# A change to a kernel

A Trainium2 kernel in raw Bass. Each change is traced through the code before it is run; then its result is given, and at the end why.

## The inputs

The reference program's inputs, by name, type and shape:

~~~text
dense_ctx: float32 [1024, 16]
ids: int32 [1024, 39]
tbl_0: float32 [1000, 16]
tbl_1: float32 [1250, 16]
tbl_2: float32 [1250, 16]
tbl_3: float32 [125000, 16]
tbl_4: float32 [12500, 16]
tbl_5: float32 [1000, 16]
tbl_6: float32 [125000, 16]
tbl_7: float32 [1250, 16]
tbl_8: float32 [125000, 16]
tbl_9: float32 [1000, 16]
tbl_10: float32 [12500, 16]
tbl_11: float32 [12500, 16]
tbl_12: float32 [125000, 16]
tbl_13: float32 [1000, 16]
tbl_14: float32 [125000, 16]
tbl_15: float32 [1250, 16]
tbl_16: float32 [12500, 16]
tbl_17: float32 [1000, 16]
tbl_18: float32 [1250, 16]
tbl_19: float32 [1000, 16]
tbl_20: float32 [1250, 16]
tbl_21: float32 [1000, 16]
tbl_22: float32 [125000, 16]
tbl_23: float32 [125000, 16]
tbl_24: float32 [1250, 16]
tbl_25: float32 [12500, 16]
tbl_26: float32 [1250, 16]
tbl_27: float32 [1000, 16]
tbl_28: float32 [1250, 16]
tbl_29: float32 [1000, 16]
tbl_30: float32 [1000, 16]
tbl_31: float32 [125000, 16]
tbl_32: float32 [1000, 16]
tbl_33: float32 [125000, 16]
tbl_34: float32 [1250, 16]
tbl_35: float32 [125000, 16]
tbl_36: float32 [12500, 16]
tbl_37: float32 [125000, 16]
tbl_38: float32 [1000, 16]
W_top1: float32 [272, 512]
b_top1: float32 [512]
W_top2: float32 [512, 256]
b_top2: float32 [256]
W_top3: float32 [256, 1]
L0_rec_w0: float32 [39, 39, 128]
L0_rec_w1: float32 [39, 64, 128]
L0_rec_w2: float32 [39, 64, 128]
L0_rec_b0: float32 [128]
L0_rec_b1: float32 [128]
L0_rec_b2: float32 [128]
~~~

## The kernel

This version passes the check below. Parts that the changes do not touch are left out, as marked.

~~~python
from contextlib import ExitStack
import concourse.bass as bass
from concourse import mybir
F32 = mybir.dt.float32
F32R = mybir.dt.float32r
BF16 = mybir.dt.bfloat16
I32 = mybir.dt.int32
ALU = mybir.AluOpType
ACT = mybir.ActivationFunctionType
AX_X = mybir.AxisListType.X
P = 128
FIELDS = 39
DIM = 16
SHIFTS = FIELDS // 2 + 1
SPC = P // FIELDS
ROWS0 = SPC * FIELDS
CHUNKS0 = -(-SHIFTS // SPC)
XROWS = FIELDS + CHUNKS0 * SPC - 1
UNITS = 128
HALF = UNITS // 2
CHUNKS = (FIELDS + 1) // 2
N = 512
DPT = N // P
TPB = DIM // DPT
PAIRS = CHUNKS // 2
PAIRS0 = -(-CHUNKS0 // 2)
KINDS = {1: "UPVPUPVPVP", 0: "UUUU", 2: "UUVUPUVPVP"}
ORDER = (1, 0, 2)
EARLY_OUT = (0, 2, 3) + (4,) * PAIRS
SPLITS = {layer: len(kinds) - kinds.count("U") for layer, kinds in KINDS.items()}
PE_ORDER = {1: (0, 1, 2, 3, 4, 5, 6, 7, 8, 9), 2: (0, 1, 2, 3, 4, 5, 6, 7, 8, 9)}
WHOLE_SLOTS = 6
SPLIT_SLOTS = 4
GATHERS_AFTER = {1: (0, 1, 0, 0, 8), 2: (2, 2, 2)}
GATHERS_EARLY = (20, 10, 9)
GATHERS_OF_TILE = (10, 10, 11, 8)
D2_AFTER = 6
XT_AFTER = 3
X1_AFTER = 2
TRANSPOSES_AFTER = 1
TILES_IN_PART_01 = 3
TILES_IN_PART_2 = 2
DEFER = 2
LOADS = 5
CPL = CHUNKS // LOADS
TWICE = 2
EMB_AFTER = 6
D0_AFTER = 4
AHEAD = 2
WARM_UP = 10
SMALL_RUNS = ((0, 3), (17, 22), (26, 31))
SMALL = tuple(f for start, stop in SMALL_RUNS for f in range(start, stop))
TABLE_ROWS = 125
TERMS = 3
IDS_PER_BANK = 4
FIRST_WARM_UP = 24
TABLES_OF_ACT = 4
FILL_UP = 10
GATHER_GROUPS = (12, 12, 8, 7)
class Tile:
    def __init__(self, first, turn=None):
        self.first, self.turn = first, turn
    def plus(self, n):
        return Tile(self.first + n, self.turn)
    def count(self, each, offset=0):
        fixed = each * self.first + offset
        return fixed if self.turn is None else self.turn * (each * TPB) + fixed
    def blocks(self, each=1, offset=0):
        fixed = each * (self.first // TPB) + offset
        return fixed if self.turn is None else self.turn * each + fixed
    def visits(self, ring, each=1, offset=0):
        fixed = each * (self.first // ring) + offset
        return fixed if self.turn is None else self.turn * (each * TPB // ring) + fixed
def wait(eng, semaphore, value):
    if not isinstance(value, int) or value > 0:
        eng.wait_ge(semaphore, value)
def build_kernel(nc, dense_ctx, ids, tables, W_top1, b_top1, W_top2, b_top2, W_top3,
                 w0, w1, w2, b0, b1, b2, y):
    B = ids.shape[0]
    BLOCKS = B // P
    TILES = BLOCKS * TPB
    CTX = dense_ctx.shape[1]
# ... lines 83 to 86 left out
    TURNS = (TILES - 2 * AHEAD) // TPB
    WEIGHT_LOADS = 12
    assert all(kinds[-1] != "U" for layer, kinds in KINDS.items() if layer)
    x_rows = nc.dram_tensor("x_rows", (TILES, XROWS, N), F32, kind="Internal").ap()
    w0_k = nc.dram_tensor("w0_k", (FIELDS, XROWS, UNITS), F32, kind="Internal").ap()
    w0_h = nc.dram_tensor("w0_h", (XROWS, FIELDS, UNITS), F32, kind="Internal").ap()
    with ExitStack() as ctx:
        def sb(name, shape, dt=F32):
            return ctx.enter_context(nc.sbuf_tensor(name, shape, dt))
        def bank(name):
            return ctx.enter_context(nc.psum_tensor(name, [P, N], F32))
        def sem(name):
            return ctx.enter_context(nc.semaphore(name))
        ident = sb("ident", [P, P])
# ... lines 101 to 105 left out
        def runs(places):
            found = []
            for n, (layer, c) in enumerate(places):
                if c == CHUNKS - 1:
                    continue
                if found and (layer, c) == (found[-1][1], found[-1][2] + found[-1][3]):
                    found[-1][3] += 1
                else:
                    found.append([n, layer, c, 1])
            return found
        w_whole = sb("w_whole", [P, len(whole_chunks), UNITS])
        w_head = sb("w_head", [P, len(split_chunks), UNITS], F32R)
        w_rest = sb("w_rest", [P, len(split_chunks), UNITS], F32R)
        bias = sb("bias", [P, 3])
        bias_t1 = sb("bias_t1", [P, M1])
        bias_t2 = sb("bias_t2", [P, M2])
        wt3 = sb("wt3", [P, M2])
        ctx_rows = sb("ctx_rows", [P, BLOCKS, CTX])
        idx_next = sb("idx_next", [P, FIELDS], I32)
        idx = sb("idx", [P, FIELDS], I32)
        gathered = sb("gathered", [P, FIELDS, DIM])
        emb = sb("emb", [P, SPC, FIELDS * DIM])
        xt_and_ctx = sb("xt_and_ctx", [HALF + CTX, 2, N])
        xt = xt_and_ctx[0:FIELDS]
        ctx_t = xt_and_ctx[HALF:HALF + CTX].rearrange("p a n -> p (a n)")
        x_shift = sb("x_shift", [P, CHUNKS0, N])
        ring = x_shift[0:FIELDS, 3, 0:XROWS]
        selector = x_shift[0:FIELDS, 1:3, :].rearrange("p c n -> p (c n)")[:, 0:CHUNKS0 * ROWS0]
        selector = selector.rearrange("p (c q) -> p c q", q=ROWS0)
        x_rep = sb("x_rep", [P, LOADS + TWICE, CPL, N])
        whole = sb("whole", [P, WHOLE_SLOTS, 2, N])
        head = sb("head", [P, SPLIT_SLOTS, 2, N], F32R)
        rest = sb("rest", [P, SPLIT_SLOTS, 2, N], F32R)
        w0a, w0b = (whole[:, slot].rearrange("p a n -> p (a n)")[:, 0:CHUNKS0 * UNITS]
                    .rearrange("p (c s) -> p c s", s=UNITS) for slot in range(2))
# ... lines 141 to 147 left out
        at = [0]
        def in_x_rep(rows, size, first=0):
            at[0] += size
            return flat[first:first + rows, at[0] - size:at[0]]
# ... lines 152 to 176 left out
        x0_bank = [bank("x0_even"), bank("x0_odd")]
        x12_banks = ctx.enter_context(nc.psum_tensor("x12_banks", [P, 2, N], F32))
        x1_bank, x2_bank = x12_banks[:, 0, :], x12_banks[:, 1, :]
        whole_psum = ctx.enter_context(nc.psum_tensor("whole_psum", [P, 2, N], F32))
# ... lines 181 to 205 left out
        s_ident0 = sem("ident_zeroed")
        s_ident = sem("ident_ready")
        s_ring = sem("ring_ready")
        s_first = sem("first_rows_copied")
        s_select = sem("first_shift_selected")
        s_ids0 = sem("first_ids_loaded")
        s_ids = sem("next_ids_loaded")
        s_idx = sem("idx_ready")
        s_gather = [sem(f"gather_landed_{g}") for g in range(len(GATHER_GROUPS))]
        s_emb = sem("emb_ready")
        s_x0 = sem("x0_transposed")
        s_xt = sem("xt_ready")
        s_stored = sem("x_rows_stored")
        s_shift = sem("x_shift_loaded")
        s_rep = [sem(f"x_rep_loaded_{g}") for g in range(LOADS + TWICE)]
        s_prod = sem("products_made")
        s_head = sem("heads_made")
        s_rest_p = sem("rests_made_by_pool")
        s_rest_v = sem("rests_made_by_vector")
        s_used = sem("products_used")
        s_split_h = sem("weight_heads_made")
        s_split = sem("weights_split")
        s_wt = sem("top_weights_loaded")
        s_zero = sem("ctx_terms_zeroed")
        s_wheads = sem("ctx_weight_heads_made")
# ... lines 231 to 245 left out
        s_out = sem("y_stored")
        def before(t, layer, j, kinds="UPV"):
            def among(which, upto=None):
                return sum(kind in kinds for kind in KINDS[which][:upto])
            here = among(layer, j)
            if t.turn is None and t.first < 0:
                return here
            last = t.turn is None and t.first == TILES - 1
            for which in ORDER[:ORDER.index(layer)]:
                if not (which == 0 and last):
                    here += among(which)
            return t.count(sum(among(which) for which in ORDER), among(0) + here)
        def number(t, layer, j, kinds):
            return before(Tile(t.first), layer, j, kinds)
        def rep_place(t, g):
            return g + LOADS if g < TWICE and t.first % 2 else g
        def wait_rep(eng, t, g):
            loads = 48 if g == LOADS - 1 else 32
            eng.wait_ge(s_rep[rep_place(t, g)], t.visits(2, loads, loads) if g < TWICE else t.count(loads, loads))
# ... lines 265 to 267 left out
        def earlier(t, layer, j, kinds, back):
            now = run_order.index((t.first, layer, j))
            found = [x for x in run_order[:now] if KINDS[x[1]][x[2]] in kinds]
            if len(found) < back:
                return None
            step, layer, j = found[-back]
            return Tile(step, t.turn), layer, j
        def kind_of(product):
            return KINDS[product[1]][product[2]]
        def wait_used(eng, product):
            t, layer, j = product
            place = j if layer == 0 else PE_ORDER[layer].index(j)
            eng.wait_ge(s_used, before(t, layer, 0) + place + 1)
        def wait_rest(eng, product):
            kind = kind_of(product)
            eng.wait_ge(s_rest_p if kind == "P" else s_rest_v, before(*product, kind) + 1)
        def split_slot(product):
            return number(*product, "PV") % SPLIT_SLOTS
        in_period = TPB * sum(kind in "UP" for kinds in KINDS.values() for kind in kinds)
        def ring_place(product):
            return number(*product, "UP") % in_period % WHOLE_SLOTS
        place_of = {(step, layer, j): ring_place((Tile(step), layer, j)) for step, layer, j in run_order
                    if KINDS[layer][j] in "UP"}
        def before_in_place(t, layer, j):
            now = run_order.index((t.first, layer, j))
            found = [x for x in run_order[:now] if place_of.get(x) == place_of[t.first, layer, j]]
            if not found:
                return None
            step, layer, j = found[-1]
            return Tile(step, t.turn), layer, j
        def whole_slot(product):
            return whole[:, ring_place(product)]
        def stage(t, layer):
            if t.turn is None and t.first < 0:
                return 0
            last = t.turn is None and t.first == TILES - 1
            return t.count(3, {1: 1, 0: 2, 2: 3}[layer] - (1 if last and layer == 2 else 0))
        def z_of(t, layer):
            return z[stage(Tile(t.first), layer) % 2]
        group_of = [g for g, size in enumerate(GATHER_GROUPS) for _ in range(size)]
        def wait_gathers(eng, t, groups):
            for g in groups:
                first = GATHER_GROUPS[g] - sum(group_of[f] == g for f in SMALL)
                eng.wait_ge(s_gather[g], t.blocks(16 * GATHER_GROUPS[g], 16 * first))
        def repeated(g):
            return CPL - (g == LOADS - 1)
        def by_two(g):
            return [[0, HALF], [2 * N, repeated(g)], [1, N]]
        def source(row, first, pattern):
            return bass.AP(tensor=row.tensor, offset=row.offset + first * N, ap=pattern)
        def steps(eng, body, turns=TURNS):
            for t in range(-AHEAD, LOOP0):
                body(Tile(t))
            with eng.Fori(0, turns) as turn:
                for k in range(TPB):
                    body(Tile(LOOP0 + k, turn))
            for t in range(LOOP0 + turns * TPB, TILES):
                body(Tile(t))
        def has_layers12(t):
            return t.turn is not None or t.first >= 0
        def has_layer0(t):
            return t.turn is not None or -1 <= t.first < TILES - 1
        def has_transposes(t):
            return t.turn is not None or t.first < TILES - AHEAD
        mlp_jobs = [(1, 0, m) for m in range(M1)] + [(2, 0, m) for m in range(M2)]
        mlp_jobs += [(1, 1, m) for m in range(M1)] + [(2, 1, m) for m in range(M2)] + [(3, 1, 0)]
        mlp_jobs.insert(M1 + M2 + 2, (3, 0, 0))
        assert B == 2 * N
        early_jobs = M1
        def mlp_bank(n):
            return mlp[2 + n % 2] if n < early_jobs else mlp[n % len(mlp)]
        small_groups = []
        for start, stop in SMALL_RUNS:
            for f in range(start, stop):
                i = SMALL.index(f)
# ... lines 343 to 345 left out
        def load_tables(eng, which):
            for i in which:
                eng.dma_start(small_table[:, before_small[i]:before_small[i + 1], :],
                              tables[SMALL[i]].rearrange("(p c) d -> p c d", p=TABLE_ROWS)).then_inc(s_table, 16)
        def is_first(t):
            return t.turn is None and t.first == 0
        def is_last(t):
            return t.turn is None and t.first == TILES - 1
        block = ctx.enter_context(nc.Block())
        @block.sync
        def _(sp):
# ... lines 357 to 359 left out
            def load_indices(t):
                copied = t.plus(1).blocks(1, 1)
                if t.first % TPB == TPB - 1 and (t.turn is not None or copied + 1 < BLOCKS):
                    sp.wait_ge(s_idx, copied)
                    rows = by_block[copied + 1] if t.turn is None else by_block[bass.ds(copied + 1, 1)]
                    sp.dma_start(idx_next[:], rows).then_inc(s_ids, 16)
            sp.dma_start(w0_k[:, 0:FIELDS, :], w0).then_inc(s_w0_ext, 16)
            sp.dma_start(w0_k[:, FIELDS:, :], w0[:, 0:XROWS - FIELDS, :]).then_inc(s_w0_ext, 16)
            sp.dma_start(w0_h[0:FIELDS, :, :], w0).then_inc(s_w0_ext, 16)
            sp.dma_start(w0_h[FIELDS:, :, :], w0[0:XROWS - FIELDS, :, :]).then_inc(s_w0_ext, 16)
            load_tables(sp, range(TABLES_OF_ACT, len(SMALL)))
            sp.dma_start(ctx_rows[:], dense_ctx.rearrange("(b p) c -> p b c", p=P)).then_inc(s_ctx_rows, 16)
# ... lines 372 to 387 left out
            for layer, w in ((1, w1), (2, w2)):
                rows = w.rearrange("h k s -> (h k) s")
                sp.dma_start(w_loaded[layer][:, 0:CHUNKS - 1, :],
                             rows[0:whole_rows].rearrange("(c p) s -> p c s", p=P)).then_inc(s_w, 16)
                for half in range(2):
                    sp.dma_start(w_loaded[layer][half * HALF:(half + 1) * HALF, CHUNKS - 1, :],
                                 rows[whole_rows:]).then_inc(s_w, 16)
            for n, b in enumerate((b0, b1, b2)):
                sp.dma_start(bias[:, n:n + 1], b.rearrange("(s a) -> s a", a=1)).then_inc(s_w, 16)
# ... lines 397 to 400 left out
            sp.dma_start(wt3[:], W_top3.rearrange("(c p) a -> p (c a)", p=P),
                         allow_slow_non_contiguous=True).then_inc(s_w, 16)
            def load_rep(t, groups):
                nxt = t.plus(1)
                row = x_rows[nxt.count(1)] if nxt.turn is None else x_rows[bass.ds(nxt.count(1), 1)]
                for g in groups:
                    user = t.plus(-1) if g < TWICE else t
                    if user.turn is not None or user.first >= 0:
                        sp.wait_ge(s_prod, before(user, 2, (g + 1) * (CPL // 2)))
                    elif t.first == 0 and g == 0:
                        sp.wait_ge(s_split, 1)
                    place = rep_place(nxt, g)
                    sp.dma_start(x_rep[0:HALF, place, 0:repeated(g)],
                                 source(row, 2 * CPL * g, by_two(g))).then_inc(s_rep[place], 16)
                    if g == LOADS - 1:
                        sp.dma_start(x_rep[:, place, CPL - 1, :],
                                     source(row, FIELDS - 1, [[0, P], [1, N]])).then_inc(s_rep[place], 16)
            def body(t):
                first = has_layer0(t) and not has_layers12(t)
                if has_layer0(t) and not first:
                    load_rep(t, range(TWICE))
                load_indices(t)
                if has_transposes(t):
                    nxt = t.plus(AHEAD)
                    row = x_rows[nxt.count(1)] if nxt.turn is None else x_rows[bass.ds(nxt.count(1), 1)]
                    wait(sp, s_xt, nxt.count(1, 1))
                    now = xt[:, nxt.first % 2, :]
                    sp.dma_start(source(row, 0, [[N, FIELDS], [1, N]]), now).then_inc(s_stored, 16)
                    if not first and has_layer0(t):
                        sp.wait_ge(s_prod, before(t, 0, PAIRS0))
                    sp.dma_start(source(row, FIELDS, [[N, XROWS - FIELDS], [1, N]]),
                                 now[0:XROWS - FIELDS, :]).then_inc(s_stored, 16)
                    if first:
                        load_rep(t, range(LOADS))
                        sp.wait_ge(s_prod, before(t, 0, PAIRS0))
                    wait(sp, s_stored, nxt.count(32, 32))
                    for r in range(SPC if has_layer0(t) else 0):
                        src = source(row, r, [[N, FIELDS], [SPC * N, CHUNKS0], [1, N]])
                        sp.dma_start(x_shift[FIELDS * r:FIELDS * (r + 1), :, :], src).then_inc(s_shift, 16)
                if has_layer0(t) and not first:
                    load_rep(t, range(TWICE, LOADS))
            steps(sp, body, TURNS - 2)
            sp.wait_ge(s_prod, before(Tile(TILES - 2), 2, PAIRS))
            sp.dma_start(wt1, W_top1[0:2 * P].rearrange("(c p) m -> p c m", p=P)).then_inc(s_wt, 16)
            sp.dma_start(wt1c, W_top1[2 * P:]).then_inc(s_wt, 16)
            sp.dma_start(wt2, W_top2.rearrange("(c p) m -> p c m", p=P)).then_inc(s_wt, 16)
            sp.wait_ge(s_w0_load, 16 * 2 * SPC)
            sp.wait_ge(s_out, 16)
        @block.gpsimd
        def _(pool):
            def copy_indices():
                nc.gpsimd.tensor_copy(idx[:], idx_next[:]).then_inc(s_idx, 1)
            def gather(f):
                nc.gpsimd.indirect_dma_start(
                    gathered[:, f, :], None, tables[f],
                    bass.IndirectOffsetOnAxis(ap=idx[:, f:f + 1], axis=0)).then_inc(s_gather[group_of[f]], 16)
            def rests(t, layer, fields, refill=None):
                split = [j for j, kind in enumerate(KINDS[layer]) if kind == "P"]
                for n, j in enumerate(split):
                    product = t, layer, j
                    if refill is not None and j == split[-2]:
                        pool.wait_ge(s_emb, refill)
                        pool.wait_ge(s_ids, refill * 16)
                    if refill is not None and j == split[-1]:
                        pool.wait_ge(s_idx, refill)
                    pool.wait_ge(s_head, before(t, layer, j, "PV") + 1)
                    nc.gpsimd.tensor_tensor(rest[:, split_slot(product)], whole_slot(product),
                                            head[:, split_slot(product)].bitcast(F32),
# ... lines 469 to 479 left out
            nc.gpsimd.affine_select(out=ident[:], in_=ident[:], compare_op=ALU.not_equal, fill=1.0,
                                    base=0, pattern=[[-1, P]], channel_multiplier=1).then_inc(s_ident, 1)
            for each in row_kinds:
                at = sum(row_kinds[:row_kinds.index(each)])
# ... lines 484 to 497 left out
            def body(t):
                if not has_layers12(t):
                    return
                ahead = t.plus(AHEAD)
                k = ahead.first % TPB
                refill = None
                if t.turn is None and t.first < LOOP0:
                    fields = early[:GATHERS_EARLY[1 + t.first]]
                    del early[:GATHERS_EARLY[1 + t.first]]
                elif t.turn is None and ahead.blocks(1, 1) >= BLOCKS:
                    fields = []
                else:
                    first = sum(GATHERS_OF_TILE[:k])
                    fields = list(range(first, first + GATHERS_OF_TILE[k]))
                    if k == 0:
                        refill = ahead.blocks(1, 1)
                rests(t, 1, fields, refill)
                rests(t, 2, fields)
            steps(pool, body, TURNS - 1)
        @block.scalar
        def _(act):
            load_tables(act, range(TABLES_OF_ACT))
            act.wait_ge(s_ctx_t, 1)
            for half in range(B // N):
                nc.scalar.copy(ctx_t[:, half * N:(half + 1) * N], mlp[half][0:CTX, :]).then_inc(s_ctx, 1)
            act.wait_ge(s_table, 16 * len(SMALL))
            nc.scalar.copy(table_terms[:, :, 0, :], small_table).then_inc(s_high, 1)
            act.wait_ge(s_left, 1)
            nc.scalar.copy(table_terms[:, :, 1, :], small_left).then_inc(s_mid, 1)
            act.wait_ge(s_w, 16 * WEIGHT_LOADS)
            for layer in (1, 2):
                n = split_chunks.index((layer, CHUNKS - 1))
# ... lines 530 to 532 left out
            for n, layer, c, count in runs(split_chunks):
                mm = nc.scalar.copy(w_head[:, n:n + count, :], w_loaded[layer][:, c:c + count, :])
            mm.then_inc(s_split_h, 1)
            def relu(out, z_rows, b):
                return nc.scalar.activation(out, z_rows, ACT.Relu, bias=b)
            def relu_by_sample(direct, t, z_rows, b):
                d = t.first % TPB * DPT
                return relu(direct[:, :, d:d + DPT].rearrange("p b d -> p d b"),
                            z_rows.rearrange("p (d b) -> p d b", d=DPT), b)
            def mlp_out(n):
                layer, half, m = mlp_jobs[n]
                full = mlp_bank(n)
                act.wait_ge(s_mm, n + 1)
                if layer == 1:
                    relu(h1[half][:, m, :], full, bias_t1[:, m:m + 1]).then_inc(s_act, 1)
                elif layer == 2:
                    relu(h2[:, m, half * N:(half + 1) * N], full, bias_t2[:, m:m + 1]).then_inc(s_act, 1)
                else:
                    nc.scalar.copy(y_row[:, half * N:(half + 1) * N], full[0:1, :]).then_inc(s_act, 1)
            def load_odd_rows(t, groups):
                nxt = t.plus(1)
                row = x_rows[nxt.count(1)] if nxt.turn is None else x_rows[bass.ds(nxt.count(1), 1)]
                act.wait_ge(s_stored, nxt.count(32, 32))
                for g in groups:
                    user = t.plus(-1) if g < TWICE else t
                    if user.turn is not None or user.first >= 0:
                        act.wait_ge(s_prod, before(user, 2, (g + 1) * (CPL // 2)))
                    place = rep_place(nxt, g)
                    act.dma_start(x_rep[HALF:P, place, 0:repeated(g)],
                                  source(row, 2 * CPL * g + 1, by_two(g))).then_inc(s_rep[place], 16)
            def heads(t, layer, upto=None, start=0, loads={}):
                split = [j for j, kind in enumerate(KINDS[layer]) if kind != "U"]
                for j in split[start:upto]:
                    product = t, layer, j
                    act.wait_ge(s_prod, before(t, layer, j) + 1)
                    last = earlier(t, layer, j, "PV", SPLIT_SLOTS)
                    if last is not None:
                        wait_used(act, last)
                    src = whole_slot(product) if kind_of(product) == "P" else whole_psum[:]
                    nc.scalar.copy(head[:, split_slot(product)], src).then_inc(s_head, 1)
                    if j in loads:
                        load_odd_rows(t, loads[j])
            def out_layer2(t):
                act.wait_ge(s_used, before(t, 2, PAIRS))
                if t.first % TPB == 0:
                    wait(act, s_part2, t.blocks())
                elif t.first % TPB == TILES_IN_PART_2:
                    wait(act, s_sum2, t.blocks())
                relu_by_sample(direct2, t, z_of(t, 2)[:], bias[:, 2:3]).then_inc(s_d2, 1)
            def spread(t):
                wait_gathers(act, t, range(len(GATHER_GROUPS)))
                if is_first(t):
                    act.wait_ge(s_small, len(small_groups))
                wait(act, s_x0, t.count(1))
                nc.scalar.copy(emb[:], gathered[:].rearrange("p f d -> p (f d)").unsqueeze(1)
                               .to_broadcast([P, SPC, FIELDS * DIM])).then_inc(s_emb, 1)
            def next_block_starts(t):
                first = t.plus(AHEAD + 1)
                return first.first % TPB == 0 and (first.turn is not None or first.first < TILES)
            def transposed(t):
                nxt = t.plus(AHEAD)
                act.wait_ge(s_x0, nxt.count(1, 1))
                wait(act, s_stored, nxt.count(32, -32))
                nc.scalar.copy(xt[:, nxt.first % 2, :],
                               x0_bank[nxt.first % 2][0:FIELDS, :]).then_inc(s_xt, 1)
            def wait_direct01(t):
                if t.first % TPB == 0:
                    wait(act, s_part01, t.blocks())
                elif t.first % TPB == TILES_IN_PART_01:
                    wait(act, s_sum01, t.blocks())
            def out_layer1(t):
                zz = z_of(t, 1)
                act.wait_ge(s_used, before(t, 1, PAIRS))
                relu(x2_bank[0:HALF, :], zz[0:HALF, :], bias[0:HALF, 1:2]).then_inc(s_x2, 1)
                relu(x2_bank[HALF:P, :], zz[0:HALF, :], bias[0:HALF, 1:2]).then_inc(s_x2, 1)
                wait_direct01(t)
                relu_by_sample(direct01[HALF:P], t, zz[HALF:P, :], bias[HALF:P, 1:2]).then_inc(s_d01, 1)
            def next_x1(t):
                zz = z_of(t, 0)
                act.wait_ge(s_used, before(t, 0, PAIRS0))
                relu(x1_bank[0:HALF, :], zz[0:HALF, :], bias[0:HALF, 0:1]).then_inc(s_x1, 1)
                relu(x1_bank[HALF:P, :], zz[0:HALF, :], bias[0:HALF, 0:1]).then_inc(s_x1, 1)
            def next_direct(t):
                nxt = t.plus(1)
                wait_direct01(nxt)
                relu_by_sample(direct01[0:HALF], nxt, z_of(t, 0)[HALF:P, :], bias[HALF:P, 0:1]).then_inc(s_d01, 1)
            def body(t):
                if not has_layers12(t):
                    if not has_layer0(t):
                        spread(Tile(0))
                    if has_transposes(t):
                        transposed(t)
                    if not has_layer0(t):
                        nc.scalar.copy(x_shift[0:ROWS0, 0, :], x0_bank[0][0:ROWS0, :]).then_inc(s_first, 1)
                    else:
                        load_odd_rows(t, range(LOADS))
                        next_x1(t)
                        next_direct(t)
                    return
                for n in range(SPLITS[1] + 1):
                    if n == D2_AFTER and (t.turn is not None or t.first > 0):
                        out_layer2(t.plus(-1))
                    if n == XT_AFTER and has_transposes(t):
                        transposed(t)
                    heads(t, 1, start=n, upto=n + 1, loads={1: [0], 2: [1]} if has_layer0(t) else {})
                out_layer1(t)
                for n in range(SPLITS[2] + 1):
                    if n == X1_AFTER and has_layer0(t):
                        next_x1(t)
                    if n == EMB_AFTER and next_block_starts(t):
                        spread(t.plus(AHEAD + 1))
                    if n == D0_AFTER and has_layer0(t):
                        next_direct(t)
                    if is_last(t):
                        for job in range(EARLY_OUT[n], EARLY_OUT[n + 1]):
                            mlp_out(job)
                    heads(t, 2, start=n, upto=n + 1, loads={6: [2], 7: [3], 9: [4]} if has_layer0(t) else {})
            steps(act, body, TURNS - 1)
            out_layer2(Tile(TILES - 1))
            for n in range(early_jobs, len(mlp_jobs)):
                mlp_out(n)
            act.wait_ge(s_act, len(mlp_jobs))
            act.dma_start(y.rearrange("b a -> a b"), y_row).then_inc(s_out, 16)
            act.wait_ge(s_out, 16)
        @block.vector
        def _(dve):
            nc.vector.memset(ident[:], 0.0).then_inc(s_ident0, 1)
            for w in (w0a, w0b):
                nc.vector.memset(w, 0.0).then_inc(s_w0_zero, 1)
            dve.wait_ge(s_ids0, 16)
            nc.vector.tensor_copy(ids_f, idx[:]).then_inc(s_ids_f, 1)
            dve.wait_ge(s_row_ids, len(row_kinds))
            for i, each in enumerate(rows_of):
                at = sum(row_kinds[:row_kinds.index(each)])
                dve.wait_ge(s_ids_bank, min(i // IDS_PER_BANK * IDS_PER_BANK + IDS_PER_BANK, len(SMALL)))
                nc.vector.tensor_tensor(
                    onehots[:, before_small[i]:before_small[i + 1], :],
# ... lines 670 to 675 left out
            dve.wait_ge(s_ident, 1)
            nc.vector.tensor_copy(ring[:, 0:FIELDS], ident[0:FIELDS, 0:FIELDS]).then_inc(s_ring, 1)
            nc.vector.tensor_copy(ring[:, FIELDS:XROWS], ident[0:FIELDS, 0:XROWS - FIELDS]).then_inc(s_ring, 1)
            dve.wait_ge(s_ring, 2)
            windows = bass.AP(tensor=ring[:].tensor, offset=ring[:].offset,
# ... lines 681 to 690 left out
            def split_ctx(half):
                now = ctx_t[:, half * N:(half + 1) * N]
                dve.wait_ge(s_ctx, 2)
                if half:
                    dve.wait_ge(s_mm, M1)
                for rows in (low, high):
                    nc.vector.tensor_copy(ctx_terms[rows, :], now).then_inc(s_cheads, 1)
                dve.wait_ge(s_cheads, 2 * (half + 1))
                nc.vector.tensor_tensor(ctx_terms[middle, :], now, ctx_terms[high, :].bitcast(F32),
                                        ALU.subtract).then_inc(s_crest, 1)
# ... lines 701 to 724 left out
            def product(t, layer, j, xk, x0, rows):
                now = t, layer, j
                if kind_of(now) == "V":
                    out = whole_psum
                    last = earlier(t, layer, j, "V", 1)
                    if last is not None:
                        wait_rest(dve, last)
                else:
                    out = whole_slot(now)
                    last = before_in_place(t, layer, j)
                    if last is not None and kind_of(last) == "U":
                        wait_used(dve, last)
                    elif last is not None:
                        wait_rest(dve, last)
                width = x0.shape[1]
                nc.vector.tensor_tensor(out[0:rows, 0:width, :],
                                        xk[0:rows, :].unsqueeze(1).to_broadcast([rows, width, N]),
                                        x0, ALU.mult).then_inc(s_prod, 1)
            def split_top_weights():
                dve.wait_ge(s_wt, 48)
                dve.wait_ge(s_zero, 2)
                for rows in (low, middle, high):
                    nc.vector.tensor_copy(wt1c_terms[rows, :], wt1c).then_inc(s_wheads, 1)
                dve.wait_ge(s_wheads, 3)
                nc.vector.tensor_tensor(wt1c_terms[high, :], wt1c, wt1c_terms[high, :].bitcast(F32),
                                        ALU.subtract).then_inc(s_wrest, 1)
            def rest_of(product):
                dve.wait_ge(s_head, before(*product, "PV") + 1)
                nc.vector.tensor_tensor(rest[:, split_slot(product)], whole_psum[:],
                                        head[:, split_slot(product)].bitcast(F32),
                                        ALU.subtract).then_inc(s_rest_v, 1)
            def layer12(t, layer, xk):
                later = []
                for j in range(PAIRS):
                    if layer == 1 and (2 * j) % CPL == 0:
                        wait_rep(dve, t, 2 * j // CPL)
                    c = 2 * j % CPL
                    product(t, layer, j, xk, x_rep[:, rep_place(t, 2 * j // CPL), c:c + 2, :], P)
                    if KINDS[layer][j] == "V":
                        later.append(j)
                    while later and (later[0] <= j - DEFER or j == PAIRS - 1 or
                                     KINDS[layer][j + 1] == "V"):
                        rest_of((t, layer, later.pop(0)))
            def add_tiles(direct, tiles, done):
                nc.vector.tensor_reduce(direct[:, :, DIM], direct[:, :, 0:tiles * DPT], AX_X, ALU.add).then_inc(done, 1)
            def add_rest(out, direct, tiles, t, part, done):
                b = t.blocks()
                cols = out[:, b * P:(b + 1) * P] if t.turn is None else out[:, bass.ds(b * P, P)]
                dve.wait_ge(part, t.blocks(1, 1))
                nc.vector.tensor_reduce(cols, direct[:, :, tiles * DPT:], AX_X, ALU.add).then_inc(done, 1)
            def add_rest_of_block(t):
                dve.wait_ge(s_d01, t.count(2, 2))
                add_rest(sum01, direct01, TILES_IN_PART_01, t, s_part01, s_sum01)
                dve.wait_ge(s_d2, t.count(1, 1))
                add_rest(sum2, direct2, TILES_IN_PART_2, t, s_part2, s_sum2)
            def add_in_gap(t):
                last = t.plus(-1)
                if t.first % TPB == 0 and (t.turn is not None or t.first > 0):
                    add_rest_of_block(last)
                if t.first % TPB == TILES_IN_PART_2:
                    dve.wait_ge(s_d2, last.count(1, 1))
                    add_tiles(direct2, TILES_IN_PART_2, s_part2)
                if t.first % TPB == TILES_IN_PART_01:
                    dve.wait_ge(s_d01, last.count(2, 2))
                    add_tiles(direct01, TILES_IN_PART_01, s_part01)
            def body(t):
                if has_layers12(t):
                    dve.wait_ge(s_x1, t.count(2, 2))
                    layer12(t, 1, x1_bank)
                if has_layer0(t):
                    nxt = t.plus(1)
                    dve.wait_ge(s_xt, nxt.count(1, 1))
                    wait(dve, s_shift, nxt.count(16 * SPC))
                    for j in range(PAIRS0):
                        c = slice(2 * j, min(2 * j + 2, CHUNKS0))
                        if has_layers12(t):
                            product(t, 0, j, x0_bank[nxt.first % 2], x_shift[0:ROWS0, c, :], ROWS0)
                        else:
                            dve.wait_ge(s_first, 1)
                            dve.wait_ge(s_select, j + 1)
                            product(t, 0, j, x_shift[0:ROWS0, 0, :],
                                    first_shift[j][0:ROWS0, 0:c.stop - c.start, :], ROWS0)
                if is_last(t):
                    split_top_weights()
                if has_layers12(t):
                    add_in_gap(t)
                    dve.wait_ge(s_x2, t.count(2, 2))
                    layer12(t, 2, x2_bank)
            steps(dve, body)
# ... lines 814 to 816 left out
        def _(pe):
# ... lines 818 to 823 left out
            for b in range(BLOCKS):
                mm = nc.tensor.transpose(mlp[b * P // N][0:CTX, b * P % N:b * P % N + P],
                                         ctx_rows[:, b, :], ident[:])
            mm.then_inc(s_ctx_t, 1)
            def keep_busy(count):
                for n in range(count):
                    nc.tensor.matmul(z[1][:], onehots[:, n % 4, :],
                                     onehots[:, 0:N // P, :].rearrange("p c b -> p (c b)"), start=True, stop=True)
            pe.wait_ge(s_onehot, len(SMALL))
            keep_busy(FIRST_WARM_UP)
            pe.wait_ge(s_low, 1)
            for i in range(len(SMALL)):
                for c in range(before_small[i], before_small[i + 1]):
                    mm = nc.tensor.matmul(small_sums[i], onehots[:, c, :],
                                          table_terms[:, c, :, :].rearrange("p s d -> p (s d)"),
                                          start=(c == before_small[i]), stop=(c == before_small[i + 1] - 1))
                mm.then_inc(s_summed, 1)
            pe.wait_ge(s_small, len(small_groups))
            wait_gathers(pe, Tile(0), range(3))
            keep_busy(WARM_UP)
            pe.wait_ge(s_w0, 1)
            def select(j):
                for i in range(2 * j, min(2 * j + 2, CHUNKS0)):
                    mm = nc.tensor.matmul(first_shift[j][0:ROWS0, i - 2 * j, :], selector[:, i, :], xt[:, 0, :],
                                          start=True, stop=True)
                mm.then_inc(s_select, 1)
            def layer12(t, layer, j):
                zz = z_of(t, layer)
                now = t, layer, j
                if kind_of(now) == "U":
                    pe.wait_ge(s_prod, before(*now) + 1)
                    terms = [(w_whole[:, whole_chunks.index((layer, 2 * j + i)), :], whole_slot(now)[:, i, :])
                             for i in range(2)]
                else:
                    wait_rest(pe, now)
                    terms = []
                    for i in range(2):
                        n = split_chunks.index((layer, 2 * j + i))
                        hd, rs = head[:, split_slot(now), i, :], rest[:, split_slot(now), i, :]
                        if 2 * j + i < CHUNKS - 1:
                            terms += [(w_rest[:, n, :], hd), (w_head[:, n, :], hd), (w_head[:, n, :], rs)]
                        else:
                            terms += [(w_head[:, n, :], hd), (w_rest[:, n, :], rs)]
                for i, (w, x) in enumerate(terms):
                    mm = nc.tensor.matmul(zz[:], w, x, start=(j == PE_ORDER[layer][0] and i == 0),
                                          stop=(j == PE_ORDER[layer][-1] and i == len(terms) - 1))
                mm.then_inc(s_used, 1)
            def mlp_job(n):
# ... lines 872 to 875 left out
                if layer == 1:
                    terms = [(wt1c_terms[:, units], ctx_terms[:]), (wt1[:, 0, units], sum01[:, cols]),
                             (wt1[:, 1, units], sum2[:, cols])]
                    if m == 0:
                        pe.wait_ge(s_crest, half + 1)
                        pe.wait_ge(s_sum01, TILES // TPB * (half + 1) // (B // N))
                        pe.wait_ge(s_sum2, TILES // TPB * (half + 1) // (B // N))
                elif layer == 2:
                    terms = [(wt2[:, c, units], h1[half][:, c, :]) for c in range(M1)]
# ... lines 885 to 890 left out
                for i, (w, x) in enumerate(terms):
                    if layer > 1:
                        pe.wait_ge(s_act, mlp_jobs.index((layer - 1, half, i)) + 1)
                    mm = nc.tensor.matmul(out, w, x, start=(i == 0), stop=(i == len(terms) - 1))
                mm.then_inc(s_mm, 1)
            def layer0(t, j):
                pe.wait_ge(s_prod, before(t, 0, j) + 1)
                for i in range(2 * j, min(2 * j + 2, CHUNKS0)):
                    mm = nc.tensor.matmul(z_of(t, 0)[:], w0s[0:ROWS0, i, :],
                                          whole_slot((t, 0, j))[0:ROWS0, i - 2 * j, :],
                                          start=(i == 0), stop=(i == CHUNKS0 - 1))
                mm.then_inc(s_used, 1)
            def body(t):
                if has_layers12(t):
                    wait(pe, s_d01, t.count(2, 1))
                    for j in PE_ORDER[1][:TRANSPOSES_AFTER]:
                        layer12(t, 1, j)
                if has_transposes(t):
                    nxt = t.plus(AHEAD)
                    if nxt.first % TPB == 0:
                        wait(pe, s_emb, nxt.blocks(1, 1))
                    if has_layers12(t):
                        pe.wait_ge(s_prod, before(t.plus(-1), 0, PAIRS0))
                    out = x0_bank[nxt.first % 2]
                    for i in range(DPT):
                        d = nxt.first % TPB * DPT + i
                        rows = emb[:].rearrange("p r (f d) -> p (r f) d", d=DIM)[:, :, d]
                        mm = nc.tensor.transpose(out[0:ROWS0, i * P:(i + 1) * P], rows, ident[:])
                    mm.then_inc(s_x0, 1)
                if has_layers12(t):
                    for j in PE_ORDER[1][TRANSPOSES_AFTER:]:
                        layer12(t, 1, j)
                if has_layer0(t):
                    if has_layers12(t):
                        wait(pe, s_d2, t.count(1))
                    if not has_layers12(t):
                        pe.wait_ge(s_ring, 3)
                        pe.wait_ge(s_xt, 1)
                        pe.wait_ge(s_ctx, 2)
                        for j in range(2):
                            select(j)
                    for j in range(PAIRS0):
                        layer0(t, j)
                        if not has_layers12(t) and j + 2 < PAIRS0:
                            select(j + 2)
                    if not has_layers12(t):
                        pe.wait_ge(s_split, 1)
                        pe.wait_ge(s_split_h, 1)
                        for n in range(FILL_UP):
                            nc.tensor.matmul(z[1][:], w_head[:, n % (N // UNITS), :],
                                             w_head[:, 0:N // UNITS, :].rearrange("p c s -> p (c s)"),
                                             start=True, stop=True)
                if has_layers12(t):
                    if has_layer0(t):
                        wait(pe, s_d01, t.count(2, 2))
                    else:
                        pe.wait_ge(s_wrest, 1)
                        pe.wait_ge(s_wt, 48)
                        for n in range(early_jobs):
                            mlp_job(n)
                        wait(pe, s_d2, t.count(1))
                    for j in PE_ORDER[2]:
                        layer12(t, 2, j)
# ... lines 954 to 956 left out
def kernel(**inputs):
# ... lines 958 to 965 left out
    for name in ["dense_ctx", "ids"] + tables + rest:
        a = np.ascontiguousarray(inputs[name])
        arrays["in_" + name] = a
        aps[name] = nc.dram_tensor("in_" + name, a.shape, mybir.dt.from_np(a.dtype), kind="ExternalInput").ap()
    y = nc.dram_tensor("y", (inputs["ids"].shape[0], 1), F32, kind="ExternalOutput").ap()
# ... lines 971 to 974 left out
~~~

## The check

Each version is built for the chip and then run in the instruction-level simulator with its race detector on. The run must end, and the outputs must be finite and agree with the reference within bounds. A version can fail by a data race, a semaphore race, a deadlock, NaN or inf, wrong values, a read of memory that it has not written, or a refusal by the build. The simulator fills memory that was never written with NaN and refuses most reads of bytes that still belong to an earlier tile.

## Change 1, to the kernel above

~~~diff
--- before.py
+++ after.py
@@ -36,6 +36,9 @@
 GATHERS_OF_TILE = (10, 10, 11, 8)
 D2_AFTER = 6
 XT_AFTER = 3
+X0_AFTER = 2
+DIM_GROUPS = ((0, 1), (2,), (3,), (4, 5))
+FIRST_DIM = (0, 3, 6, 9, 12, 13)
 X1_AFTER = 2
 TRANSPOSES_AFTER = 1
 TILES_IN_PART_01 = 3
@@ -125,6 +128,10 @@
         idx = sb("idx", [P, FIELDS], I32)
         gathered = sb("gathered", [P, FIELDS, DIM])
         emb = sb("emb", [P, SPC, FIELDS * DIM])
+        emb_by_dim = emb[:, 0, :].rearrange("p (d f) -> p d f", f=FIELDS)
+        free_of_emb = emb[:, 1:SPC, :].rearrange("p r q -> p (r q)")
+        x0_rows = free_of_emb[:, 0:N]
+        turned = free_of_emb[:, N:N + SPC * P].rearrange("p (g b) -> p g b", b=P)
         xt_and_ctx = sb("xt_and_ctx", [HALF + CTX, 2, N])
         xt = xt_and_ctx[0:FIELDS]
         ctx_t = xt_and_ctx[HALF:HALF + CTX].rearrange("p a n -> p (a n)")
@@ -215,6 +222,8 @@
         s_emb = sem("emb_ready")
         s_x0 = sem("x0_transposed")
         s_xt = sem("xt_ready")
+        s_x0_rows = sem("x0_rows_loaded")
+        s_x0_copied = sem("x0_copied")
         s_stored = sem("x_rows_stored")
         s_shift = sem("x_shift_loaded")
         s_rep = [sem(f"x_rep_loaded_{g}") for g in range(LOADS + TWICE)]
@@ -313,8 +322,8 @@
             return CPL - (g == LOADS - 1)
         def by_two(g):
             return [[0, HALF], [2 * N, repeated(g)], [1, N]]
-        def source(row, first, pattern):
-            return bass.AP(tensor=row.tensor, offset=row.offset + first * N, ap=pattern)
+        def source(row, first, pattern, column=0):
+            return bass.AP(tensor=row.tensor, offset=row.offset + first * N + column, ap=pattern)
         def steps(eng, body, turns=TURNS):
             for t in range(-AHEAD, LOOP0):
                 body(Tile(t))
@@ -327,6 +336,13 @@
             return t.turn is not None or t.first >= 0
         def has_layer0(t):
             return t.turn is not None or -1 <= t.first < TILES - 1
+        def packed(t):
+            return t.turn is not None
+        def stored(t):
+            plain = t.turn is None and t.first < AHEAD + 2
+            return t.count(32, 32) if plain else t.count(32 * DPT, -32 * (DPT - 1) * (AHEAD + 2) + 32 * DPT)
+        def x0_loads(t):
+            return t.turn is not None or t.first > AHEAD
         def has_transposes(t):
             return t.turn is not None or t.first < TILES - AHEAD
         mlp_jobs = [(1, 0, m) for m in range(M1)] + [(2, 0, m) for m in range(M2)]
@@ -424,19 +440,37 @@
                     nxt = t.plus(AHEAD)
                     row = x_rows[nxt.count(1)] if nxt.turn is None else x_rows[bass.ds(nxt.count(1), 1)]
                     wait(sp, s_xt, nxt.count(1, 1))
-                    now = xt[:, nxt.first % 2, :]
-                    sp.dma_start(source(row, 0, [[N, FIELDS], [1, N]]), now).then_inc(s_stored, 16)
-                    if not first and has_layer0(t):
+                    if packed(t):
+                        for i in range(DPT):
+                            d = nxt.first % TPB * DPT + i
+                            g = min(d // SPC, DIM // SPC - 1) if d < DIM - 1 else DIM // SPC
+                            rows = (d - FIRST_DIM[g]) * FIELDS
+                            slot = turned[:, g % SPC, :]
+                            sp.dma_start(source(row, 0, [[N, FIELDS], [1, P]], i * P),
+                                         slot[rows:rows + FIELDS, :]).then_inc(s_stored, 16)
+                            sp.dma_start(source(row, FIELDS, [[N, XROWS - FIELDS], [1, P]], i * P),
+                                         slot[rows:rows + XROWS - FIELDS, :]).then_inc(s_stored, 16)
                         sp.wait_ge(s_prod, before(t, 0, PAIRS0))
-                    sp.dma_start(source(row, FIELDS, [[N, XROWS - FIELDS], [1, N]]),
-                                 now[0:XROWS - FIELDS, :]).then_inc(s_stored, 16)
+                    else:
+                        now = xt[:, nxt.first % 2, :]
+                        sp.dma_start(source(row, 0, [[N, FIELDS], [1, N]]), now).then_inc(s_stored, 16)
+                        if not first and has_layer0(t):
+                            sp.wait_ge(s_prod, before(t, 0, PAIRS0))
+                        sp.dma_start(source(row, FIELDS, [[N, XROWS - FIELDS], [1, N]]),
+                                     now[0:XROWS - FIELDS, :]).then_inc(s_stored, 16)
                     if first:
                         load_rep(t, range(LOADS))
                         sp.wait_ge(s_prod, before(t, 0, PAIRS0))
-                    wait(sp, s_stored, nxt.count(32, 32))
+                    wait(sp, s_stored, stored(nxt))
                     for r in range(SPC if has_layer0(t) else 0):
                         src = source(row, r, [[N, FIELDS], [SPC * N, CHUNKS0], [1, N]])
                         sp.dma_start(x_shift[FIELDS * r:FIELDS * (r + 1), :, :], src).then_inc(s_shift, 16)
+                    if x0_loads(nxt):
+                        if packed(t):
+                            wait(sp, s_x0_copied, t.count(1, -1))
+                        for r in range(SPC):
+                            sp.dma_start(x0_rows[FIELDS * r:FIELDS * (r + 1), :],
+                                         source(row, 0, [[N, FIELDS], [1, N]])).then_inc(s_x0_rows, 16)
                 if has_layer0(t) and not first:
                     load_rep(t, range(TWICE, LOADS))
             steps(sp, body, TURNS - 2)
@@ -552,7 +586,8 @@
             def load_odd_rows(t, groups):
                 nxt = t.plus(1)
                 row = x_rows[nxt.count(1)] if nxt.turn is None else x_rows[bass.ds(nxt.count(1), 1)]
-                act.wait_ge(s_stored, nxt.count(32, 32))
+                if 0 in groups:
+                    wait(act, s_stored, stored(nxt))
                 for g in groups:
                     user = t.plus(-1) if g < TWICE else t
                     if user.turn is not None or user.first >= 0:
@@ -584,17 +619,33 @@
                 if is_first(t):
                     act.wait_ge(s_small, len(small_groups))
                 wait(act, s_x0, t.count(1))
-                nc.scalar.copy(emb[:], gathered[:].rearrange("p f d -> p (f d)").unsqueeze(1)
-                               .to_broadcast([P, SPC, FIELDS * DIM])).then_inc(s_emb, 1)
+                if is_first(t):
+                    nc.scalar.copy(emb[:], gathered[:].rearrange("p f d -> p (f d)").unsqueeze(1)
+                                   .to_broadcast([P, SPC, FIELDS * DIM])).then_inc(s_emb, 1)
+                else:
+                    nc.scalar.copy(emb_by_dim, gathered[:].rearrange("p f d -> p d f")).then_inc(s_emb, 1)
             def next_block_starts(t):
                 first = t.plus(AHEAD + 1)
                 return first.first % TPB == 0 and (first.turn is not None or first.first < TILES)
             def transposed(t):
                 nxt = t.plus(AHEAD)
                 act.wait_ge(s_x0, nxt.count(1, 1))
+                if packed(t):
+                    wait(act, s_stored, stored(nxt.plus(-1)))
+                    groups = DIM_GROUPS[nxt.first % TPB]
+                    first, count = groups[0] % SPC, len(groups)
+                    nc.scalar.copy(turned[0:ROWS0, first:first + count, :],
+                                   x0_bank[0][0:ROWS0, 0:count * P].rearrange("p (g b) -> p g b", b=P)
+                                   ).then_inc(s_xt, 1)
+                    return
                 wait(act, s_stored, nxt.count(32, -32))
                 nc.scalar.copy(xt[:, nxt.first % 2, :],
                                x0_bank[nxt.first % 2][0:FIELDS, :]).then_inc(s_xt, 1)
+            def copy_x0(t):
+                nxt = t.plus(1)
+                wait(act, s_x0_rows, nxt.count(16 * SPC, -16 * SPC * AHEAD))
+                act.wait_ge(s_prod, before(t.plus(-1), 0, PAIRS0))
+                nc.scalar.copy(x0_bank[1][0:ROWS0, :], x0_rows[0:ROWS0, :]).then_inc(s_x0_copied, 1)
             def wait_direct01(t):
                 if t.first % TPB == 0:
                     wait(act, s_part01, t.blocks())
@@ -632,6 +683,8 @@
                 for n in range(SPLITS[1] + 1):
                     if n == D2_AFTER and (t.turn is not None or t.first > 0):
                         out_layer2(t.plus(-1))
+                    if n == X0_AFTER and has_layer0(t) and x0_loads(t.plus(1)):
+                        copy_x0(t)
                     if n == XT_AFTER and has_transposes(t):
                         transposed(t)
                     heads(t, 1, start=n, upto=n + 1, loads={1: [0], 2: [1]} if has_layer0(t) else {})
@@ -793,12 +846,15 @@
                     layer12(t, 1, x1_bank)
                 if has_layer0(t):
                     nxt = t.plus(1)
-                    dve.wait_ge(s_xt, nxt.count(1, 1))
+                    if x0_loads(nxt):
+                        wait(dve, s_x0_copied, nxt.count(1, -AHEAD))
+                    else:
+                        dve.wait_ge(s_xt, nxt.count(1, 1))
                     wait(dve, s_shift, nxt.count(16 * SPC))
                     for j in range(PAIRS0):
                         c = slice(2 * j, min(2 * j + 2, CHUNKS0))
                         if has_layers12(t):
-                            product(t, 0, j, x0_bank[nxt.first % 2], x_shift[0:ROWS0, c, :], ROWS0)
+                            product(t, 0, j, x0_bank[1 if x0_loads(nxt) else nxt.first % 2], x_shift[0:ROWS0, c, :], ROWS0)
                         else:
                             dve.wait_ge(s_first, 1)
                             dve.wait_ge(s_select, j + 1)
@@ -911,8 +967,13 @@
                         wait(pe, s_emb, nxt.blocks(1, 1))
                     if has_layers12(t):
                         pe.wait_ge(s_prod, before(t.plus(-1), 0, PAIRS0))
-                    out = x0_bank[nxt.first % 2]
-                    for i in range(DPT):
+                    if packed(t):
+                        wait(pe, s_xt, nxt.count(1))
+                    out = x0_bank[0 if packed(t) else nxt.first % 2]
+                    for i, g in enumerate(DIM_GROUPS[nxt.first % TPB] if packed(t) else ()):
+                        rows = emb[:, 0, FIRST_DIM[g] * FIELDS:(FIRST_DIM[g] + SPC) * FIELDS]
+                        mm = nc.tensor.transpose(out[0:ROWS0, i * P:(i + 1) * P], rows, ident[:])
+                    for i in range(0 if packed(t) else DPT):
                         d = nxt.first % TPB * DPT + i
                         rows = emb[:].rearrange("p r (f d) -> p (r f) d", d=DIM)[:, :, d]
                         mm = nc.tensor.transpose(out[0:ROWS0, i * P:(i + 1) * P], rows, ident[:])
~~~

### Trace

1. Hunks, in order.
- Constants: `X0_AFTER`, `DIM_GROUPS`, `FIRST_DIM`.
- SBUF views: `emb_by_dim` over `emb[:, 0]`; `x0_rows` and `turned` over `emb[:, 1:3]`.
- Semaphores: `s_x0_rows`, `s_x0_copied`.
- Helpers: `source` gains `column`; new `packed`, `stored`, `x0_loads`.
- SP: a packed tile stores `turned` by 8 DMAs in place of 2 from `xt`. The wait on `s_stored` becomes `stored(nxt)`. Three `x0_rows` loads are added.
- ACT: `load_odd_rows` waits only for group 0; `spread` has a new layout; `transposed` has a packed branch; `copy_x0` writes `x0_bank[1]`.
- DVE: layer 0 waits on `s_x0_copied` and reads bank 1.
- PE: packed transposes by group into `x0_bank[0]`.

2. Sizes. SPC=3, ROWS0=117, CHUNKS0=7, XROWS=59, DPT=4, TPB=4. `assert B == 2 * N` gives B=1024, BLOCKS=8, TILES=32, TURNS=28//4=7. `emb[:, 1:3]` holds 2·624=1248 elements; `x0_rows` takes 0..511 and `turned` 512..895, so both fit. No SBUF is added.

3. Groups. Does every dimension find its slot? On SP, d 0-2 give g0, 3-5 g1, 6-8 g2, 9-11 g3, 12-14 g4, and 15 g5 at row (15-13)·39=78. The slots are g%3. Tile 0 of a block writes g0,g1 to slots 0,1. Tile 1 (d 4..7) reuses g1 and writes g2 to slot 2. Tile 2 (d 8..11) reuses g2 and writes g3 to slot 0. Tile 3 writes g4,g5 to slots 1,2. The last read of `emb[:, 0]` ends at 16·39=624. The transpose has a [128,117] input and a 117-partition fp32 PSUM output, and `FIRST_DIM` matches the map. Legal and complete.

4. First reuse of `emb`. LOOP0 is set in left-out lines; `GATHERS_EARLY[1 + t.first]` with three entries for t=0,1, and TURNS=(TILES-2·AHEAD)//TPB, point to LOOP0=2. At t=1 SP loads `x0_rows` for nxt=3, since `x0_loads` has 3>2. PE's old transposes for tile 3 read all three replicas of `emb`. Are they finished? SP first passed `wait(sp, s_xt, 4)`, and ACT's fourth copy follows `act.wait_ge(s_x0, 4)`. They are finished. `spread` for tile 4 at ACT t=1 waits `s_x0`≥4 and writes only replica 0, which is disjoint from `x0_rows`.

5. `x0_bank[1]`. ACT at t=2 runs `copy_x0` with `s_x0_rows` ≥ 3·48-96=48, exactly the t=1 loads. It waits `before(t.plus(-1), 0, PAIRS0)`, so DVE's previous reads are over. Its own earlier read of bank 1 into `xt` for tile 3 came earlier on ACT, and SP's load waited for `s_xt`=4. DVE waits `s_x0_copied` ≥ 3-2=1. SP at t=2 waits `s_x0_copied` ≥1 before refilling `x0_rows`. A middle trip, t=10: copy needs 11·48-96=432, nine loads of 48 (nxt 3..11), and DVE needs 9 copies. The counts agree.

6. `x0_bank[0]`. PE at t=2 waits `s_prod` for layer 0 of t=1, the last DVE reader of bank 0, and `s_xt` ≥4. At t=3 it waits `s_xt` ≥5, ACT's packed copy. No two engines meet in the bank.

7. `turned` and `s_stored` in the loop. Tiles 0..3 are stored by t=-2..1 with 2 DMAs each: 4·32=128. Packed stores add 8·16=128. At t=2, `stored(4)` = 128·4-384+128=256=128+128. ACT before writing `turned` waits `stored(3)`=128. ACT's copy gates SP's next stores through `s_xt`, so DMAs of two tiles cannot mix in one count. `load_odd_rows` for groups 1..4 follows the group 0 wait on the same engine in the same tile. In-loop values close.

8. Does the loop itself cycle? SP at t stores, waits for DVE's layer 0 of t, then waits for t-1 copies. DVE's layer 0 of t needs ACT's `copy_x0(t)`, which needs loads SP made at t-1 and layer 0 products of t-1. All point backwards, so there is no cycle.

9. Which tiles are packed on each engine? `packed` is `t.turn is not None`, a property of that engine's own loop. SP: `steps(sp, body, TURNS - 2)` loops 5·4=20 tiles, t=2..21, and runs 22..31 with `Tile(t)`, turn None. ACT uses `TURNS - 1`: packed 2..25. DVE uses TURNS: 2..29. PE's call is left out. `has_transposes` on the plain tail is `t.first < 30`, so SP tiles 22..29 still store, now by the plain branch.

10. SP at t=22, nxt=24. Before it, `s_stored` is 128 + 20·128 = 2688 (`stored(23)` = 2944-256 = 2688, agreeing). `packed(t)` is false, so two DMAs run from `xt[:, 0, :]`: the total becomes 2720. ACT at t=22 is still packed and wrote `turned`, so the stored bytes are the old `xt`, written and ordered, hence no fault of access. Next comes `wait(sp, s_stored, stored(nxt))`. In `stored`, `plain = t.turn is None and t.first < AHEAD + 2` is false for 24, giving 128·24-384+128=2816. The semaphore holds 2720.

11. Can anything else raise `s_stored`? The only increments printed are SP's stores in `body`, behind this wait in SP's own program. ACT, DVE, PE and Pool carry none in the printed lines, and the semaphore's name and use leave no role for a hidden one. So 2816 is never reached.

12. The others. ACT at t=23 reaches `load_odd_rows(t, [0])`, waits `stored(24)`=2816 and stops too. DVE runs out of `s_rep`, then PE. Nothing frees SP. If LOOP0 were another value, the tail of SP would still have ten tiles, with stores of 32 against thresholds growing by 128.

13. Could values or a race be reported first? Stale rows for tile 24 go to `x_rows` but never reach `y`, since the run never ends. At t=22 SP's read of `xt` follows ACT's last write of that half (tile 2) through `s_xt`. ACT would return to `xt` only at t=26, past its own stop.

14. Weighing. The in-loop reuse of `emb`, banks and counts closes. The tail mismatch is certain on every schedule: SP adds 32 where the threshold adds 128, and blocks at t=22 with 2720 against 2816. The mixed layouts on ACT and PE in later tiles would give wrong values, but they lie behind the hang. The forecast is a deadlock.

Verdict before the run: it deadlocks (chance of passing: 3 in 100).

### Result

The version deadlocked.

~~~text
DeadlockException: Deadlock detected!
simulate(): machine quiescent with 18 timeline(s) still parked — deadlock:
  Core 0: SP waits for an instruction of its own.
  The program has branches, so an instruction said to be still to come may never run.
  Core 0: SP is stuck at I-612 (DMACopy, kernel.py:467): x_rows_stored (Sem134) is 2720 and must be >= 2816. SP I-630 (DMACopy, kernel.py:456) would add 16, but comes 12 instructions after this wait, on the same engine; 13 more instructions would add to it.
  Core 0: PE is stuck at I-4283 (Matmult, kernel.py:924): rests_made_by_vector (Sem146) is 138 and must be >= 139. DVE I-2866 (TensorTensor, kernel.p
~~~

## Trying a fix

Steps 9 and 10 found it: the SP wait in the message, `x_rows_stored` at 2720 against 2816, is `stored(24)` after two plain stores. `packed` must depend on the tile, from `AHEAD` on, instead of on each engine's loop. Its one definition also aligns ACT and PE.

~~~diff
--- before.py
+++ after.py
@@ -338,5 +338,5 @@
             return t.turn is not None or -1 <= t.first < TILES - 1
         def packed(t):
-            return t.turn is not None
+            return t.turn is not None or t.first >= AHEAD
         def stored(t):
             plain = t.turn is None and t.first < AHEAD + 2
~~~

SP, ACT and PE now pack tiles 2 to 29. Stores total 128 + 28·128 = 3712, which equals `stored(31)`. The 29 `x0_rows` loads give 1392, the count awaited by the copy at t=30. Group indices depend on `first % TPB`, so the plain tail agrees with the loop. The risks are LOOP0 differing from 2, a left-out view sharing `emb`, or a value fault in the packed layout that the hang hid; each looks small. Chance of passing: 85 in 100.

The patched version passed the check.

The pass confirms that SP's waits are met through the tail and that the outputs agree, though not on a chip. The patch cures the fault and gives up nothing of the change; it carries the packing, with the waits of the packed branches, through the plain tail. Changing `stored` alone would leave the engines' layouts at odds. The forecast assumed LOOP0 = 2, a left-out value; the first run's counts already imply it.

## Why change 1 failed

The rule is from the code: a wait must not exceed the increments that can precede it. Before the change every tile issued two stores and waited for `nxt.count(32, 32)`, in the loop and in the peeled tiles alike, so the length of an engine's loop did not matter. A chip would hang too: the Trainium skill's page "Debugging Trainium Hangs" lists unsatisfiable semaphore waits as a cause.

The trace in hindsight. The forecast was right, and by the real cause; step 10 decided it.

Step 12 has one false clause: "the tail of SP would still have ten tiles". SP's loop covers 20 of 32 tiles, so the tail is 12 − LOOP0, ten only for LOOP0 = 2.

Step 4 inferred LOOP0 = 2, which is left out; the message's two counts bear it out. Step 11 guessed that no hidden line increments `s_stored`. The message counts 14 adders still to come, which is two plain stores for each of tiles 23 to 29.

Step 12's order, DVE and then PE, agrees with the message: six V products per tile make 138 rests after tiles 0 to 22, and DVE stops in tile 23. Step 9 left PE's loop open.

The second fault of step 14, mixed layouts in later tiles, was not reached in the failing run. The patched version lacks it, as tiles 2 to 29 are packed on SP, ACT and PE alike.

To carry over. When a peeled loop gets a new branch that changes the number of semaphore increments per tile, compare the branch's test with the test in the threshold formula at the first tile of each engine's loop and at the first tile after it. Here a test on `t.turn` depended on each engine's own number of turns.
